# A change to a kernel

A Trainium2 kernel in raw Bass. Each change is traced through the code before it is run; then its result is given, and at the end why.

## The inputs

From the reference program:

~~~python
kernel_name = 'mk_conv_preact_d2_conv_nchw64_r2_238195'
~~~

The reference program's inputs, by name, type and shape:

~~~text
x: float32 [4, 32, 128, 128]
L0_conv_W_in: float32 [255, 32]
L0_conv_W_dw: float32 [85, 1, 3, 3]
L0_conv_fft_weight: float32 [85, 1, 1, 8, 5]
L0_conv_W_out: float32 [32, 85]
L1_conv_W_in: float32 [255, 32]
L1_conv_W_dw: float32 [85, 1, 3, 3]
L1_conv_fft_weight: float32 [85, 1, 1, 8, 5]
L1_conv_W_out: float32 [32, 85]
~~~

## The kernel

This version passes the check below. Parts that the changes do not touch are left out, as marked.

~~~python
from contextlib import ExitStack
import numpy as np
import concourse.bass as bass
import concourse.mybir as mybir
F32 = mybir.dt.float32
F16 = mybir.dt.float16
I32 = mybir.dt.int32
ALU = mybir.AluOpType
ACT = mybir.ActivationFunctionType
AX = mybir.AxisListType
LAYERS = 2
B, C, H, W = 4, 32, 128, 128
HID = 85
P = 8
Q = 4
BW = W // Q
TH, TW = 16, 8
PIX = TH * TW
STRIPS = BW // TW
TPS = H // TH
TPI = STRIPS * TPS
LT = B * TPI
TILES = LAYERS * LT
ALL = LAYERS * B * STRIPS
SC = (H + 2) * TW
SW = H * TW
IW = H * BW
GC = Q * HID
XS = 16.0
WS = 32.0
BS = 256.0
US = 1 / 128
SS = XS * WS
EPS = 1e-5
HI, LO = 0, 1
LEAD = 3
DRAIN = 4
WARM = 32
OUT = 4
KH = P * (P // 2 + 1)
A, BB, T = range(3)
KINDS = 3
GROUPS = [((HI, 0, HI), (HI, 1, HI)),
# ... lines 44 to 46 left out
PASSES = [(A, -1), (A, 0), (A, 1), (BB, -1), (BB, 0), (BB, 1), (T, -1)]
NPASS = len(PASSES)
ORDER = (0, 1, -1)
PROJECTIONS = 3
TAPS = 11
PLACED = PROJECTIONS + TAPS
PAIRS_HI = [(k, q) for k in (0, 1, 3) for q in range(Q)]
PAIRS_LO = [(2, q) for q in range(Q)]
THIRDS = [(k, q) for q in range(Q) for k in range(3)]
PIECES = ((0, 72), (72, H))
FIRST_LOADS = [(PAIRS_HI[0::2], PAIRS_LO[0::2], THIRDS[0::3]), (PAIRS_HI[1::2], PAIRS_LO[1::2], THIRDS[1::3]),
               ([], [], THIRDS[2::3])]
STATS = [(0, 0), (0, 1), (1, 0), (0, 2), (1, 1), (0, 3), (1, 2), (1, 3)]
GATHER = {1: 8, 2: 36, 3: 40, 4: 68, 5: 72, 6: 100, 7: 132}
READ, AGGREGATE = 1, 5
SUMMING = {1: range(8), 2: (17, 21, 24, 25, 29, 32, 33, 37), 3: (49, 53, 56, 57, 61, 64, 65, 69)}
def build(nc, x_in, edges_in, w_raw, w_fft, w_out, basis, inverse, squares, fold, sums, y_out):
    ctx = ExitStack()
    with ctx:
        def sb(name, shape, dt=F32):
            return ctx.enter_context(nc.sbuf_tensor(name, shape, dt))
        def sem(name):
            return ctx.enter_context(nc.semaphore(name))
# ... lines 70 to 73 left out
        parts = [sb(f"parts{i}", [128, 2, 3, SC], F16) for i in range(2)]
        stack = [sb(f"stack{i}", [128, KINDS, Q, SC], F16) for i in range(2)]
        yo = [sb(f"yo{i}", [128, SW]) for i in range(2)]
        edge = [yo[0][:, :].rearrange("p (b s h) -> p b s h", b=B, s=2), edge1]
        bas = sb("bas", [128, 2, 128], F16)
        inv = sb("inv", [128, 2, 128], F16)
        squares_sb = sb("squares_sb", [128, 2, 128])
        id32, same = squares_sb[:, 0, :], squares_sb[:, 1, :]
        own = sb("own", [128, Q])
        apart = sb("apart", [128, Q, 2 * STRIPS * 6])
        fold_sb = sb("fold_sb", [KH, 128])
        raw = [sb(f"raw{i}", [128, 12 * HID]) for i in range(LAYERS)]
        win = [r[:, 0:3 * HID] for r in raw]
        wdw = [r[:, 3 * HID:] for r in raw]
        fft = [sb(f"fft{i}", [KH, HID]) for i in range(LAYERS)]
        vh = sb("vh", [128, 9, HID], F16)
        vl = sb("vl", [128, 9, HID], F16)
        wh = sb("wh", [128, 3 * HID], F16)
# ... lines 92 to 99 left out
        cw = [sb(f"cw{i}", [128, NPASS, HID], F16) for i in range(LAYERS)]
        pw = [sb(f"pw{i}", [128, 2, HID], F16) for i in range(LAYERS)]
# ... lines 102 to 104 left out
        osc = [sb(f"osc{i}", [128, 1]) for i in range(LAYERS)]
        st = [sb(f"st{i}", [128, 2 * STRIPS, 6]) for i in range(LAYERS)]
        gathered = sb("gathered", [128, Q, 2 * STRIPS * 6])
        inside = sb("inside", [128, 2])
        mv = sb("mv", [128, len(STATS), 2])
        ve = sb("ve", [128, 1])
        power = sb("power", [128, 1])
        nr = sb("nr", [128, 3])
        rstd = sb("rstd", [128, len(STATS)])
        rstd_edge = sb("rstd_edge", [128, len(STATS), 2])
        table = sb("table", [128, 1])
        uh = sb("uh", [128, 2, GC], F16)
        ul = sb("ul", [128, 2, GC], F16)
        g = sb("g", [128, 2, GC])
        y32 = sb("y32", [128, 2, GC])
        yh = sb("yh", [128, 2, GC], F16)
        yl = sb("yl", [128, 2, GC], F16)
        f = sb("f", [128, 2, GC])
        ft = sb("ft", [HID, 2 * OUT, Q, 128])
        def bank(name):
            return ctx.enter_context(nc.psum_tensor(name, [128, 512], F32))
        ps_s = [bank("ps_s0"), bank("ps_s1")]
        ps_u = [bank("ps_u0"), bank("ps_u1")]
        ps_g, ps_z, ps_ft, ps_o = (bank(n) for n in ("ps_g", "ps_z", "ps_ft", "ps_o"))
        turned = [ps_g[0:3, 0:128], ps_o[0:3, 0:128]]
        folded = [ps_u[0][:, 0:HID], ps_o[:, 128:128 + HID]]
        everywhere = [ps_z[:, 0:3], ps_o[:, 256:259]]
        s_id = sem("s_id")
        s_basis = sem("s_basis")
# ... lines 134 to 147 left out
        s_weff = sem("s_weff")
        s_chain = sem("s_chain")
        s_projection = sem("s_projection")
        s_taps = sem("s_taps")
# ... lines 152 to 172 left out
        s_xn = sem("s_xn")
        s_xh = sem("s_xh")
        s_xl = sem("s_xl")
        s_stk = [[sem(f"s_stk_{kind}{i}") for kind in ("pairs", "thirds")] for i in range(2)]
        s_first = [[[sem(f"s_first_{by}_{kind}_{i}") for kind in ("pairs", "thirds")] for by in ("sp", "pool", "act")]
                   for i in range(len(PIECES))]
        s_u = sem("s_u")
        s_uh = sem("s_uh")
        s_ul = sem("s_ul")
        s_z = sem("s_z")
        s_y = sem("s_y")
        s_yh = sem("s_yh")
        s_yl = sem("s_yl")
        s_gate = sem("s_gate")
        s_gelu = sem("s_gelu")
        s_s = sem("s_s")
# ... lines 189 to 195 left out
        def need(eng, semaphore, value):
            if value > 0:
                eng.wait_ge(semaphore, value)
        def steps():
            return range(-LEAD, TILES + DRAIN)
        def live(i, offset):
            return 0 <= i + offset < TILES
        def layer(tile):
            return tile // LT
        def place(strip):
            return strip // (B * STRIPS), strip // STRIPS % B, strip % STRIPS
        def staged(i, parts_of_a_strip):
            if i < 0:
                at = 2 * (i + LEAD)
                return 1, [p for p in parts_of_a_strip.values() if at <= p < at + 2 or i == -1 and p > at]
            strip, at = i // TPS + 2, i % TPS
            return strip, [parts_of_a_strip[at]] if at in parts_of_a_strip and strip < ALL else []
        def norms(strip):
            return strip + 3 + 2 * (strip // STRIPS) + (1 if strip % STRIPS < STRIPS - 1 else 2)
        def splits(strip, n):
            return len(ORDER) * (strip + 1) + n + 1
        def load_pair(eng, strip, load, loaded, a=0, z=SC):
            k, q = load
            (part, dx, _), (part2, dx2, _) = GROUPS[k]
            src = parts[strip % 2][C * q:C * q + C, part, dx + 1:dx2 + 2, a:z]
            if dx2 == dx:
                src = src.broadcast_to([C, 2, z - a])
            eng.dma_start(stack[strip % 2][C * k:C * k + C, A:BB + 1, q, a:z], src).then_inc(loaded, 16)
        def load_third(eng, strip, load, loaded, a=0, z=SC):
            k, q = load
            z = min(z, SC - TW * k)
            eng.dma_start(stack[strip % 2][C * k:C * k + C, T, q, a:z],
                          parts[strip % 2][C * q:C * q + C, LO, 0, a + TW * k:z + TW * k]).then_inc(loaded, 16)
        def load_strip(eng, strip):
# ... lines 230 to 237 left out
            for load in PAIRS_LO:
                load_pair(eng, strip, load, s_stk[strip % 2][0])
            eng.wait_ge(s_xl, splits(strip, ORDER.index(-1)))
            for load in THIRDS:
                load_third(eng, strip, load, s_stk[strip % 2][1])
        def load_piece(eng, piece, by):
            (hi, lo, thirds), loaded = FIRST_LOADS[by], s_first[piece][by]
            first, last = PIECES[piece]
            a, z = (TW * (1 + first) if first else 0), (TW * (1 + last) if last < H else SC)
            before = len(ORDER) * piece
            for k in (0, 1, 3):
                _, (_, dx, _) = GROUPS[k]
                eng.wait_ge(s_xh, before + ORDER.index(dx) + 1)
                for load in hi:
                    if load[0] == k:
                        load_pair(eng, 0, load, loaded[0], a, z)
            eng.wait_ge(s_xl, before + ORDER.index(1) + 1)
            for load in lo:
                load_pair(eng, 0, load, loaded[0], a, z)
            eng.wait_ge(s_xl, before + ORDER.index(-1) + 1)
            for load in thirds:
                load_third(eng, 0, load, loaded[1], a - 2 * TW if a else 0, z - 2 * TW if z < SC else SC)
        def store(sp, strip):
            at = (strip - B * STRIPS) * SW
            sp.wait_ge(s_res, (strip + 1) * TPS // OUT)
            sp.dma_start(y_out[:, at:at + SW], yo[strip % 2][:, :]).then_inc(s_out[strip % 2], 16)
        @block.sync
        def _(sp):
# ... lines 266 to 278 left out
            sp.dma_start(raw[1][:, :], w_raw[1]).then_inc(s_w[1], 16)
            sp.dma_start(fft[1][:, :], w_fft[1]).then_inc(s_w[1], 16)
            load_image(1)
            for piece in range(len(PIECES)):
                load_piece(sp, piece, 0)
            for strip in range(1, ALL):
                load_strip(sp, strip)
                if strip == 1:
                    sp.dma_start(edge[0][:, 1:B, :, :], edges_in[:, 1:B, :, :]).then_inc(s_edge_in[1], 16)
                    load_image(2)
                if strip == 4:
# ... lines 290 to 297 left out
        def _(pe):
# ... lines 299 to 306 left out
            def spread_out(l, everywhere):
                pe.wait_ge(s_spread, l + 1)
                mm(everywhere, ones[:, :], spread[:, l, :], start=True, stop=True).then_inc(s_top, 1)
# ... lines 310 to 313 left out
            spread_out(0, everywhere[0])
            pe.wait_ge(s_basis, 32)
            pe.wait_ge(s_wo, 16 * LAYERS)
            pe.wait_ge(s_xl, len(ORDER))
            for k in range(WARM):
                mm(ps_ft[:, 0:256], bas[:, 0, :], inv[:, :, :].rearrange("p a n -> p (a n)"), start=True, stop=True)
            def pixels(kind, i, q, dy, rows=128):
                at = TW * (1 + TH * (i % TPS) + dy)
                return stack[(i // TPS) % 2][0:rows, kind, q, at:at + PIX]
            def conv(i, q):
                w = cw[layer(i)]
                for m, (kind, dy) in enumerate(PASSES):
                    rows = 3 * C if kind == T else 128
                    mm(ps_s[i % 2][:, HID * q:HID * (q + 1)], pixels(kind, i, q, dy, rows), w[0:rows, m, :],
                       start=(q == 0 and m == 0), stop=False)
            def project(bank, which, i, bands):
                for q in bands:
                    t = mm(bank[:, HID * q:HID * (q + 1)], pixels(A, i, q, 0), pw[layer(i)][:, which, :],
                           start=(q == 0), stop=(q == Q - 1))
                return t
            def stacks_loaded(tile, kind):
                def count(loads):
                    return 16 * (len(loads[0] + loads[1]), len(loads[2]))[kind]
                strip = tile // TPS
                if strip == 0:
                    for by, loads in enumerate(FIRST_LOADS):
                        need(pe, s_first[tile // (TPS // 2)][by][kind], count(loads))
                else:
                    pe.wait_ge(s_stk[strip % 2][kind], (strip + 1) // 2 * count((PAIRS_HI, PAIRS_LO, THIRDS)))
            def begins(tile):
                return tile % TPS == 0 or tile == TPS // 2
            def conv_begins(i):
                if begins(i):
                    stacks_loaded(i, 1)
                if i % LT == 0:
                    pe.wait_ge(s_projection, PROJECTIONS * (layer(i) + 1))
                    pe.wait_ge(s_taps, TAPS * (layer(i) + 1))
            for i in steps():
                if i == -1:
                    weights(1, turned[1], folded[1])
                if i == 1:
                    spread_out(1, everywhere[1])
                if i > 0 and live(i, 0):
                    need(pe, s_f, i - 1)
# ... lines 358 to 377 left out
                    o.then_inc(s_o, 1)
                if live(i, 0):
                    need(pe, s_gelu, i)
                    project(ps_g, 1, i, range(Q // 2))
                    if i > 0:
                        conv(i, 1)
                if live(i, 3):
                    if begins(i + 3):
                        stacks_loaded(i + 3, 0)
                    if (i + 3) % LT == 0:
                        pe.wait_ge(s_projection, PROJECTIONS * (layer(i + 3) + 1))
                        pe.wait_ge(s_weff, layer(i + 3) + 1)
                    need(pe, s_uh, i + 2)
                    need(pe, s_ul, i + 2)
                    project(ps_u[(i + 3) % 2], 0, i + 3, range(Q)).then_inc(s_u, 1)
                if live(i, 0):
                    project(ps_g, 1, i, range(Q // 2, Q)).then_inc(s_gate, 1)
                    conv(i, 2)
                if i == -1:
                    conv_begins(0)
                    conv(0, 0)
                    conv(0, 1)
                if live(i, 2):
                    k = i % 2
                    need(pe, s_uh, i + 3)
                    need(pe, s_y, i + 2)
                    mm(ps_z[:, 0:GC], bas[:, 0, :], uh[:, k, :], start=True, stop=False)
                    mm(ps_z[:, 0:GC], bas[:, 1, :], uh[:, k, :], start=False, stop=False)
                    need(pe, s_ul, i + 3)
                    mm(ps_z[:, 0:GC], bas[:, 0, :], ul[:, k, :], start=False, stop=True).then_inc(s_z, 1)
                if live(i, 0):
                    conv(i, 3)
                    s, k = ps_s[i % 2], i % 2
# ... lines 411 to 416 left out
        def _(act):
# ... lines 418 to 420 left out
            def hi_of_projection(l):
                act.wait_ge(s_scaled, l + 1)
                need(act, s_projection, PROJECTIONS * l)
                need(act, s_wl, l)
                nc.scalar.activation(wh[:, :], win[l], ACT.Copy).then_inc(s_wh, 1)
            def hi_of_taps(l):
                act.wait_ge(s_merged, l + 1)
                need(act, s_taps, TAPS * l)
                need(act, s_vl, l)
                nc.scalar.activation(vh[:, :, :].rearrange("p t o -> p (t o)"), wdw[l], ACT.Copy).then_inc(s_vh, 1)
            def rows(group):
                return slice(C * group, C * group + C)
# ... lines 433 to 447 left out
            def placing(l, n):
                if n < PROJECTIONS:
                    projection(l, n)
                elif n < PROJECTIONS + 8:
                    taps(l, (n - PROJECTIONS) // 4, (n - PROJECTIONS) % 4)
                else:
                    third(l, n - PROJECTIONS - 8)
            def hi(strip, dx, rows):
                nc.scalar.activation(
                    parts[strip % 2][:, HI, 1 + dx, TW:TW + SW].rearrange("p (r w) -> p r w", w=TW)[:, rows],
                    xn[:, rows, 1 + dx:1 + dx + TW], ACT.Copy).then_inc(s_xh, 1)
            def hi_part(strip, dx):
                act.wait_ge(s_xn, norms(strip))
                if dx == ORDER[0]:
                    need(act, s_s, (strip - 2) * TPS + 1)
                hi(strip, dx, slice(0, H))
            def hi_piece(piece):
                act.wait_ge(s_xn, 2 * piece + 2)
                for dx in ORDER:
                    hi(0, dx, slice(*PIECES[piece]))
            act.wait_ge(s_table, 1)
            nc.scalar.activation(table[:, :], table[:, :], ACT.Gelu)
            act.wait_ge(s_zero, 4 + LAYERS)
            hi_piece(0)
            hi_of_projection(0)
            hi_of_taps(0)
            hi_piece(1)
            load_piece(act, 0, 2)
            for n in (*range(PROJECTIONS), *range(PLACED - 3, PLACED)):
                placing(0, n)
            load_piece(act, 1, 2)
            for i in steps():
                if i < 0:
                    for part in staged(i, {1: 1, 3: 3, 5: 5})[1]:
                        hi_part(1, ORDER[part // 2])
                if live(i, -2):
                    need(act, s_ftp, i - 1)
                    need(act, s_o, (i - 2 - 2 * OUT) // OUT + 1)
                    nc.scalar.activation(ft[:, (i - 2) % (2 * OUT), :, :].rearrange("p q n -> p (q n)"), ps_ft[0:HID, 0:Q * 128],
                                         ACT.Copy).then_inc(s_ft, 1)
                if live(i, 3):
                    k = (i + 3) % 2
                    need(act, s_u, i + 4)
                    need(act, s_z, i + 2)
                    nc.scalar.activation(uh[:, k, :], ps_u[k][:, 0:GC], ACT.Copy, scale=US).then_inc(s_uh, 1)
                if live(i, 0):
                    need(act, s_gate, i + 1)
                    need(act, s_f, i - 1)
                    nc.scalar.activation(g[:, i % 2, :], ps_g[:, 0:GC], ACT.Gelu,
                                         scale=gsc[layer(i)][:, 0:1]).then_inc(s_gelu, 1)
                if live(i, 2):
                    need(act, s_y, i + 3)
                    need(act, s_s, i + 1)
                    nc.scalar.activation(yh[:, i % 2, :], y32[:, i % 2, :], ACT.Copy).then_inc(s_yh, 1)
                strip, mine = staged(i, {1: 1, 3: 3, 5: 5})
                if i >= 0:
                    for part in mine:
                        hi_part(strip, ORDER[part // 2])
                if i == 54:
                    hi_of_projection(1)
                if i == 58:
                    hi_of_taps(1)
                if 71 <= i <= 120 and i % TPS in (0, TPS - 1):
                    placing(1, 2 * ((i + 1) // TPS - 9) + (i % TPS == 0))
        @block.gpsimd
        def _(pool):
            nc.gpsimd.memset(power[:, :], -0.5).then_inc(s_power, 1)
            pool.wait_ge(s_power, 1)
            nc.gpsimd.memset(edge[1][:, :, :, :], 0.0).then_inc(s_cleared, 1)
            def send(e):
# ... lines 518 to 543 left out
            for piece in range(len(PIECES)):
                load_piece(pool, piece, 1)
            for i in steps():
                if live(i, 2):
                    k = i % 2
                    need(pool, s_s, i + 1)
                    need(pool, s_yh, i + 3)
                    nc.gpsimd.tensor_tensor(yl[:, k, :], y32[:, k, :], yh[:, k, :], ALU.subtract).then_inc(s_yl, 1)
                for e, at in GATHER.items():
                    if i == at:
# ... lines 554 to 566 left out
        def _(dve):
            links = [0]
            v = nc.vector
            def link(ins):
                links[0] += 1
                ins.then_inc(s_chain, 1)
                dve.wait_ge(s_chain, links[0])
# ... lines 574 to 584 left out
            def scales(l):
                dve.wait_ge(s_top, l + 1)
                every = everywhere[l]
                v.tensor_scalar(tops[:, l, 0:1], every[:, 0:1], 1e-30, None, ALU.max)
                link(v.tensor_reduce(tops[:, l, 1:2], every[:, 1:3], AX.X, ALU.max))
                link(v.tensor_scalar(tops[:, l, 1:2], tops[:, l, 1:2], 1e-30, None, ALU.max))
                link(v.tensor_scalar(p2[:, l, :].bitcast(I32), tops[:, l, :].bitcast(I32), 0x7F800000, None,
                                     ALU.bitwise_and))
                link(v.reciprocal(ip2[:, l, :], p2[:, l, :]))
                v.tensor_scalar(gsc[l][:, :], p2[:, l, 0:1], 1.0 / SS, None, ALU.mult)
                v.tensor_scalar(osc[l][:, :], p2[:, l, 0:1], p2[:, l, 1:2], 1.0 / SS, ALU.mult, ALU.mult)
# ... lines 596 to 603 left out
            def lo_of_projection(l):
                dve.wait_ge(s_wh, l + 1)
                need(dve, s_projection, PROJECTIONS * l)
                v.tensor_tensor(wl[:, :], win[l], wh[:, :], ALU.subtract).then_inc(s_wl, 1)
# ... lines 608 to 612 left out
            def spectrum(l):
                dve.wait_ge(s_fold, l + 1)
                v.tensor_scalar(weff[l][:, :], folded[l], ip2[:, l, 1:2], 1.0 / (BS * BS * US),
                                ALU.mult, ALU.mult).then_inc(s_weff, 1)
            def first_taps():
                dve.wait_ge(s_vl, 1)
                for kind in (A, BB):
                    for k in range(4):
                        _, dx, part = GROUPS[k][kind]
                        v.tensor_copy(cw[0][C * k:C * k + C, 3 * kind:3 * kind + 3, :],
                                      (vh, vl)[part][C * k:C * k + C, dx + 1::3, :]).then_inc(s_taps, 1)
            def image_stats(b, n):
                rows = H // (2 * STRIPS)
                if b == 0:
                    dve.wait_ge(s_x0[n // 2], 16)
                elif n == 0:
                    dve.wait_ge(s_x[b], 16)
                    if b == 1:
                        dve.wait_ge(s_apart, 1)
                    else:
                        dve.wait_ge(s_sent, 16 * STATS.index((0, b - 1)))
                last = v.bn_stats(st[0][:, n, :], x[:, b, rows * n:rows * n + rows, :].rearrange("p r w -> p (r w)"))
                if n == 2 * STRIPS - 1:
                    if b == 0:
                        link(last)
                    else:
                        last.then_inc(s_st, 1)
# ... lines 640 to 673 left out
            NORMALIZING = [(aggregate, variance), (refine, refine_more), (inverse_root, edge_root)]
# ... lines 675 to 689 left out
            def norm(strip):
                l, b, _ = place(strip)
                dve.wait_ge(s_norm, STATS.index((l, b)) + 1)
                dve.wait_ge(s_xl, splits(strip - 1, len(ORDER) - 1))
                normalize(strip, slice(0, H))
            def norm_piece(piece):
                dve.wait_ge(s_norm, 1)
                normalize(0, slice(*PIECES[piece]))
            def lo(strip, dx, rows):
                part = parts[strip % 2][:, :, 1 + dx, TW:TW + SW].rearrange("p a (r w) -> p a r w", w=TW)
                v.tensor_tensor(part[:, LO, rows], xn[:, rows, 1 + dx:1 + dx + TW], part[:, HI, rows],
                                ALU.subtract).then_inc(s_xl, 1)
            def lo_part(strip, dx):
                dve.wait_ge(s_xn, norms(strip))
                dve.wait_ge(s_xh, splits(strip, ORDER.index(dx)))
                lo(strip, dx, slice(0, H))
            def lo_piece(piece):
                dve.wait_ge(s_xn, 2 * piece + 2)
                for dx in ORDER:
                    dve.wait_ge(s_xh, len(ORDER) * piece + ORDER.index(dx) + 1)
                    lo(0, dx, slice(*PIECES[piece]))
            v.memset(table[:, :], 0.0).then_inc(s_table, 1)
            v.memset(ones[:, :], 1.0)
            link(v.memset(amax[:, :, :], 0.0))
            for i in range(2):
                v.memset(parts[i][:, :, :, 0:TW], 0.0).then_inc(s_zero, 1)
                v.memset(parts[i][:, :, :, SC - TW:SC], 0.0).then_inc(s_zero, 1)
            for l in range(LAYERS):
# ... lines 718 to 722 left out
            for q in range(Q):
                last = v.memset(own[C * q:C * q + C, q:q + 1], 1.0)
            link(last)
            for n in range(2 * STRIPS):
                image_stats(0, n)
            part_bands()
            maxima(0)
# ... lines 730 to 735 left out
            edge_root(0)
            norm_piece(0)
            scales(0)
            scale(0)
            merge(0)
            lo_piece(0)
            norm_piece(1)
            lo_of_projection(0)
            lo_of_taps(0)
            lo_piece(1)
            first_taps()
            spectrum(0)
            for i in steps():
                if live(i, -1):
                    k = (i - 1) % 2
# ... lines 751 to 769 left out
                def split_beside():
                    strip, mine = staged(i, {0: 0, 2: 2, 4: 4, 6: 6})
                    for part in mine:
                        if part == 0:
                            norm(strip)
                        else:
                            lo_part(strip, ORDER[part // 2 - 1])
                if i >= -1 or i == -LEAD:
                    split_beside()
                if live(i, 3):
                    k = (i + 3) % 2
                    need(dve, s_uh, i + 4)
                    need(dve, s_z, i + 2)
                    v.scalar_tensor_tensor(ul[:, k, :], ps_u[k][:, 0:GC], US, uh[:, k, :],
                                           ALU.mult, ALU.subtract).then_inc(s_ul, 1)
                if live(i, 2):
                    k = i % 2
                    need(dve, s_z, i + 3)
                    need(dve, s_yl, i + 1)
                    v.tensor_tensor(y32[:, k, :].rearrange("p (q o) -> p q o", q=Q),
                                    ps_z[:, 0:GC].rearrange("p (q o) -> p q o", q=Q),
                                    weff[layer(i + 2)][:, None, :].broadcast_to([128, Q, HID]),
                                    ALU.mult).then_inc(s_y, 1)
                if i == -2:
                    split_beside()
                if i == -LEAD:
                    maxima(1)
                if i == -1:
                    turned_maxima(1)
                if i == 2:
                    scales(1)
                    spectrum(1)
                for b, beside in SUMMING.items():
# ... lines 803 to 805 left out
                    if 0 <= i - at - AGGREGATE < len(NORMALIZING):
                        for piece in NORMALIZING[i - at - AGGREGATE]:
                            piece(e)
                for piece, at in ((scale, 53), (merge, 57), (lo_of_projection, 61), (lo_of_taps, 65)):
                    if i == at:
                        piece(1)
def fourier():
# ... lines 813 to 831 left out
def constants():
# ... lines 833 to 839 left out
        hi = m.astype(np.float16)
# ... lines 841 to 845 left out
    return {"basis": np.stack(split(full), 1), "inverse": np.stack(split(full.T), 1), "squares": np.stack([np.eye(128), np.tile(np.eye(C), (Q, Q))], 1).astype(np.float32),
            "fold": fold}
def kernel(**inputs):
# ... lines 849 to 855 left out
    for l in range(LAYERS):
        raw = {k: np.asarray(inputs[f"L{l}_conv_{k}"]) for k in ("W_in", "W_dw", "fft_weight", "W_out")}
        w_in = np.tile(raw["W_in"].T, (Q, 1))
# ... lines 859 to 864 left out
    ap = {k: nc.dram_tensor("in_" + k, a.shape, mybir.dt.from_np(a.dtype), kind="ExternalInput").ap()
          for k, a in arrays.items()}
    y = nc.dram_tensor("out_y", (Q * C, B * IW), F32, kind="ExternalOutput").ap()
    sums = [nc.dram_tensor(f"sums{e}", (128, 2 * STRIPS * 6), F32, kind="Internal").ap() for e in range(len(STATS))]
# ... lines 869 to 874 left out
~~~

## The check

Each version is built for the chip and then run in the instruction-level simulator with its race detector on. The run must end, and the outputs must be finite and agree with the reference within bounds. A version can fail by a data race, a semaphore race, a deadlock, NaN or inf, wrong values, a read of memory that it has not written, or a refusal by the build. The simulator fills memory that was never written with NaN and refuses most reads of bytes that still belong to an earlier tile. The race detector takes semaphore waits and drains, with what follows from them, as order. Queue order serves between TensorE's matmuls and transposes, except in the row-tile case below; on another engine it does not order a compute instruction's write after an earlier compute instruction's read, whatever the distance. It also counts as data races, when nothing orders them, two engines on one PSUM bank and 32-partition quadrant, reads included; two matmuls from different row tiles of one tiling mode into one bank and quadrant; and two Pool instructions in which different Q7 cores both read or both write the same 16 partitions, the cores being counted from each operand's start partition. A wait on an engine's compute instruction covers its earlier compute instructions. Most reads of SBUF or PSUM bytes last written under another tensor's name are refused, padding included.

## Change 1, to the kernel above

~~~diff
--- before.py
+++ after.py
@@ -33,10 +33,13 @@
 SS = XS * WS
 EPS = 1e-5
 HI, LO = 0, 1
-LEAD = 3
+LEAD = 2
 DRAIN = 4
-WARM = 32
+WARM = (6, 4, 8, 4, 6)
 OUT = 4
+PAIR, GROUP = 2, 4
+PAIRS, GROUPS_OF_TILES = TILES // PAIR, TILES // GROUP
+SPECTRA = (0, 0, 1)
 KH = P * (P // 2 + 1)
 A, BB, T = range(3)
 KINDS = 3
@@ -54,12 +57,13 @@
 PAIRS_LO = [(2, q) for q in range(Q)]
 THIRDS = [(k, q) for q in range(Q) for k in range(3)]
 PIECES = ((0, 72), (72, H))
-FIRST_LOADS = [(PAIRS_HI[0::2], PAIRS_LO[0::2], THIRDS[0::3]), (PAIRS_HI[1::2], PAIRS_LO[1::2], THIRDS[1::3]),
-               ([], [], THIRDS[2::3])]
+FIRST_LOADS = [[(PAIRS_HI[0::2], PAIRS_LO[0::2], THIRDS[0::3]), (PAIRS_HI[1::2], PAIRS_LO[1::2], THIRDS[1::3]),
+                ([], [], THIRDS[2::3])],
+               [(PAIRS_HI[i::2], PAIRS_LO[i::2], THIRDS[i::2]) for i in range(2)]]
 STATS = [(0, 0), (0, 1), (1, 0), (0, 2), (1, 1), (0, 3), (1, 2), (1, 3)]
 GATHER = {1: 8, 2: 36, 3: 40, 4: 68, 5: 72, 6: 100, 7: 132}
 READ, AGGREGATE = 1, 5
-SUMMING = {1: range(8), 2: (17, 21, 24, 25, 29, 32, 33, 37), 3: (49, 53, 56, 57, 61, 64, 65, 69)}
+SUMMING = {1: range(8), 2: (17, 21, 25, 26, 29, 33, 34, 37), 3: (49, 53, 57, 61, 65, 66, 69, 70)}
 def build(nc, x_in, edges_in, w_raw, w_fft, w_out, basis, inverse, squares, fold, sums, y_out):
     ctx = ExitStack()
     with ctx:
@@ -77,15 +81,16 @@
         edge = [yo[0][:, :].rearrange("p (b s h) -> p b s h", b=B, s=2), edge1]
         bas = sb("bas", [128, 2, 128], F16)
         inv = sb("inv", [128, 2, 128], F16)
+        id16 = sb("id16", [128, 128], F16)
         squares_sb = sb("squares_sb", [128, 2, 128])
         id32, same = squares_sb[:, 0, :], squares_sb[:, 1, :]
         own = sb("own", [128, Q])
-        apart = sb("apart", [128, Q, 2 * STRIPS * 6])
-        fold_sb = sb("fold_sb", [KH, 128])
-        raw = [sb(f"raw{i}", [128, 12 * HID]) for i in range(LAYERS)]
+        turned_results = sb("turned_results", [128, 2 * OUT * Q * 128])
+        raw = [turned_results[:, 0:12 * HID], yo[1][:, 0:12 * HID]]
+        last = turned_results[0:KH, (2 * OUT - 1) * Q * 128:]
+        fold_sb, fft = last[:, 0:128], [last[:, 128 + HID * i:128 + HID * (i + 1)] for i in range(LAYERS)]
         win = [r[:, 0:3 * HID] for r in raw]
         wdw = [r[:, 3 * HID:] for r in raw]
-        fft = [sb(f"fft{i}", [KH, HID]) for i in range(LAYERS)]
         vh = sb("vh", [128, 9, HID], F16)
         vl = sb("vl", [128, 9, HID], F16)
         wh = sb("wh", [128, 3 * HID], F16)
@@ -105,6 +110,7 @@
         osc = [sb(f"osc{i}", [128, 1]) for i in range(LAYERS)]
         st = [sb(f"st{i}", [128, 2 * STRIPS, 6]) for i in range(LAYERS)]
         gathered = sb("gathered", [128, Q, 2 * STRIPS * 6])
+        apart = gathered
         inside = sb("inside", [128, 2])
         mv = sb("mv", [128, len(STATS), 2])
         ve = sb("ve", [128, 1])
@@ -113,21 +119,21 @@
         rstd = sb("rstd", [128, len(STATS)])
         rstd_edge = sb("rstd_edge", [128, len(STATS), 2])
         table = sb("table", [128, 1])
-        uh = sb("uh", [128, 2, GC], F16)
-        ul = sb("ul", [128, 2, GC], F16)
+        xt = sb("xt", [128, PAIR, 2, 128], F16)
+        xf = sb("xf", [128, 2, 2, GROUP * 128], F16)
+        xs = sb("xs", [3 * C, 2, Q, GROUP * 128], F16)
         g = sb("g", [128, 2, GC])
         y32 = sb("y32", [128, 2, GC])
         yh = sb("yh", [128, 2, GC], F16)
         yl = sb("yl", [128, 2, GC], F16)
         f = sb("f", [128, 2, GC])
-        ft = sb("ft", [HID, 2 * OUT, Q, 128])
+        ft = turned_results[0:HID, :].rearrange("p (t q n) -> p t q n", q=Q, n=128)
         def bank(name):
             return ctx.enter_context(nc.psum_tensor(name, [128, 512], F32))
         ps_s = [bank("ps_s0"), bank("ps_s1")]
-        ps_u = [bank("ps_u0"), bank("ps_u1")]
-        ps_g, ps_z, ps_ft, ps_o = (bank(n) for n in ("ps_g", "ps_z", "ps_ft", "ps_o"))
+        ps_xt, ps_x, ps_g, ps_z, ps_ft, ps_o = (bank(n) for n in ("ps_xt", "ps_x", "ps_g", "ps_z", "ps_ft", "ps_o"))
         turned = [ps_g[0:3, 0:128], ps_o[0:3, 0:128]]
-        folded = [ps_u[0][:, 0:HID], ps_o[:, 128:128 + HID]]
+        folded = [ps_z[:, 8:8 + HID], ps_o[:, 128:128 + HID]]
         everywhere = [ps_z[:, 0:3], ps_o[:, 256:259]]
         s_id = sem("s_id")
         s_basis = sem("s_basis")
@@ -176,9 +182,14 @@
         s_stk = [[sem(f"s_stk_{kind}{i}") for kind in ("pairs", "thirds")] for i in range(2)]
         s_first = [[[sem(f"s_first_{by}_{kind}_{i}") for kind in ("pairs", "thirds")] for by in ("sp", "pool", "act")]
                    for i in range(len(PIECES))]
-        s_u = sem("s_u")
-        s_uh = sem("s_uh")
-        s_ul = sem("s_ul")
+        s_id16 = sem("s_id16")
+        s_xt_made = sem("s_xt_made")
+        s_xt = sem("s_xt")
+        s_dft = sem("s_dft")
+        s_xfh = sem("s_xfh")
+        s_xfl = sem("s_xfl")
+        s_xs_first = [[sem(f"s_xs_first_{by}_{h}") for by in ("sp", "pool", "act")] for h in range(2)]
+        s_xs = [sem(f"s_xs{i}") for i in range(2)]
         s_z = sem("s_z")
         s_y = sem("s_y")
         s_yh = sem("s_yh")
@@ -205,9 +216,6 @@
         def place(strip):
             return strip // (B * STRIPS), strip // STRIPS % B, strip % STRIPS
         def staged(i, parts_of_a_strip):
-            if i < 0:
-                at = 2 * (i + LEAD)
-                return 1, [p for p in parts_of_a_strip.values() if at <= p < at + 2 or i == -1 and p > at]
             strip, at = i // TPS + 2, i % TPS
             return strip, [parts_of_a_strip[at]] if at in parts_of_a_strip and strip < ALL else []
         def norms(strip):
@@ -241,7 +249,7 @@
             for load in THIRDS:
                 load_third(eng, strip, load, s_stk[strip % 2][1])
         def load_piece(eng, piece, by):
-            (hi, lo, thirds), loaded = FIRST_LOADS[by], s_first[piece][by]
+            (hi, lo, thirds), loaded = FIRST_LOADS[piece][by], s_first[piece][by]
             first, last = PIECES[piece]
             a, z = (TW * (1 + first) if first else 0), (TW * (1 + last) if last < H else SC)
             before = len(ORDER) * piece
@@ -251,12 +259,30 @@
                 for load in hi:
                     if load[0] == k:
                         load_pair(eng, 0, load, loaded[0], a, z)
+            if piece == 0:
+                for q in range(Q):
+                    load_spectrum(eng, 0, q, s_xs_first[0][by], (by,))
             eng.wait_ge(s_xl, before + ORDER.index(1) + 1)
             for load in lo:
                 load_pair(eng, 0, load, loaded[0], a, z)
             eng.wait_ge(s_xl, before + ORDER.index(-1) + 1)
             for load in thirds:
                 load_third(eng, 0, load, loaded[1], a - 2 * TW if a else 0, z - 2 * TW if z < SC else SC)
+        def turns_at(p):
+            return PAIR * p - 12 if p >= 8 else p - 4
+        def leaves_at(h):
+            return turns_at(2 * h + 1) + 2
+        def loads_at(h, q):
+            return 4 * h - 6 + q if h > 2 else (3, 3, 4, 4)[q]
+        turning = {turns_at(p): p for p in range(4, PAIRS)}
+        transforming = {turns_at(p) + 1: p for p in range(4, PAIRS)}
+        leaving = {leaves_at(h): h for h in range(2, GROUPS_OF_TILES)}
+        def load_spectrum(eng, h, q, loaded, rows=range(3)):
+            need(eng, s_z, GROUP * (h - 1))
+            for k in rows:
+                eng.wait_ge((s_xfh, s_xfl)[SPECTRA[k]], h + 1)
+                eng.dma_start(xs[C * k:C * k + C, h % 2, q, :],
+                              xf[C * q:C * q + C, h % 2, SPECTRA[k], :]).then_inc(loaded, 16)
         def store(sp, strip):
             at = (strip - B * STRIPS) * SW
             sp.wait_ge(s_res, (strip + 1) * TPS // OUT)
@@ -281,6 +307,8 @@
             load_image(1)
             for piece in range(len(PIECES)):
                 load_piece(sp, piece, 0)
+            for q in (0, 1):
+                load_spectrum(sp, 1, q, s_xs_first[1][0])
             for strip in range(1, ALL):
                 load_strip(sp, strip)
                 if strip == 1:
@@ -314,9 +342,37 @@
             spread_out(0, everywhere[0])
             pe.wait_ge(s_basis, 32)
             pe.wait_ge(s_wo, 16 * LAYERS)
-            pe.wait_ge(s_xl, len(ORDER))
-            for k in range(WARM):
-                mm(ps_ft[:, 0:256], bas[:, 0, :], inv[:, :, :].rearrange("p a n -> p (a n)"), start=True, stop=True)
+            pe.wait_ge(s_id16, 1)
+            def warm(n):
+                for _ in range(n):
+                    mm(ps_ft[:, 0:256], bas[:, 0, :], inv[:, :, :].rearrange("p a n -> p (a n)"), start=True, stop=True)
+            def turn(p):
+                strip = PAIR * p // TPS
+                pe.wait_ge(s_xl, (1 if p < 2 else 1 + len(ORDER)) if strip == 0 else splits(strip, 0))
+                need(pe, s_xt, p)
+                for j in range(PAIR):
+                    at = TW + PIX * ((PAIR * p + j) % TPS)
+                    for part in (HI, LO):
+                        col = 128 * (2 * j + part)
+                        m = mm(ps_xt[:, col:col + 128], parts[strip % 2][:, part, 1, at:at + PIX], id16[:, :],
+                               start=True, stop=True)
+                m.then_inc(s_xt_made, 1)
+            def transform(p):
+                pe.wait_ge(s_xt, p + 1)
+                if p % 2 == 0:
+                    need(pe, s_xfh, p // 2)
+                    need(pe, s_xfl, p // 2)
+                for j in range(PAIR):
+                    out = ps_x[:, 128 * ((PAIR * p + j) % GROUP):128 * ((PAIR * p + j) % GROUP) + 128]
+                    mm(out, xt[:, j, HI, :], bas[:, 0, :], start=True, stop=False)
+                    mm(out, xt[:, j, HI, :], bas[:, 1, :], start=False, stop=False)
+                    m = mm(out, xt[:, j, LO, :], bas[:, 0, :], start=False, stop=True)
+                m.then_inc(s_dft, 1)
+            for p in range(4):
+                turn(p)
+                warm(WARM[p])
+                transform(p)
+            warm(WARM[4])
             def pixels(kind, i, q, dy, rows=128):
                 at = TW * (1 + TH * (i % TPS) + dy)
                 return stack[(i // TPS) % 2][0:rows, kind, q, at:at + PIX]
@@ -326,17 +382,26 @@
                     rows = 3 * C if kind == T else 128
                     mm(ps_s[i % 2][:, HID * q:HID * (q + 1)], pixels(kind, i, q, dy, rows), w[0:rows, m, :],
                        start=(q == 0 and m == 0), stop=False)
-            def project(bank, which, i, bands):
+            def gate(i, bands):
                 for q in bands:
-                    t = mm(bank[:, HID * q:HID * (q + 1)], pixels(A, i, q, 0), pw[layer(i)][:, which, :],
+                    t = mm(ps_g[:, HID * q:HID * (q + 1)], pixels(A, i, q, 0), pw[layer(i)][:, 1, :],
                            start=(q == 0), stop=(q == Q - 1))
                 return t
+            def spectra_loaded(h):
+                if h == 0:
+                    for by in range(3):
+                        pe.wait_ge(s_xs_first[0][by], 16 * Q)
+                elif h == 1:
+                    for by in range(2):
+                        pe.wait_ge(s_xs_first[1][by], 16 * 2 * 3)
+                else:
+                    pe.wait_ge(s_xs[h % 2], 16 * 3 * Q * (h // 2))
             def stacks_loaded(tile, kind):
                 def count(loads):
                     return 16 * (len(loads[0] + loads[1]), len(loads[2]))[kind]
                 strip = tile // TPS
                 if strip == 0:
-                    for by, loads in enumerate(FIRST_LOADS):
+                    for by, loads in enumerate(FIRST_LOADS[tile // (TPS // 2)]):
                         need(pe, s_first[tile // (TPS // 2)][by][kind], count(loads))
                 else:
                     pe.wait_ge(s_stk[strip % 2][kind], (strip + 1) // 2 * count((PAIRS_HI, PAIRS_LO, THIRDS)))
@@ -344,14 +409,15 @@
                 return tile % TPS == 0 or tile == TPS // 2
             def conv_begins(i):
                 if begins(i):
+                    stacks_loaded(i, 0)
                     stacks_loaded(i, 1)
                 if i % LT == 0:
                     pe.wait_ge(s_projection, PROJECTIONS * (layer(i) + 1))
                     pe.wait_ge(s_taps, TAPS * (layer(i) + 1))
             for i in steps():
-                if i == -1:
+                if i == 3:
                     weights(1, turned[1], folded[1])
-                if i == 1:
+                if i == 4:
                     spread_out(1, everywhere[1])
                 if i > 0 and live(i, 0):
                     need(pe, s_f, i - 1)
@@ -378,33 +444,32 @@
                     o.then_inc(s_o, 1)
                 if live(i, 0):
                     need(pe, s_gelu, i)
-                    project(ps_g, 1, i, range(Q // 2))
+                    gate(i, range(Q // 2))
                     if i > 0:
                         conv(i, 1)
-                if live(i, 3):
-                    if begins(i + 3):
-                        stacks_loaded(i + 3, 0)
-                    if (i + 3) % LT == 0:
-                        pe.wait_ge(s_projection, PROJECTIONS * (layer(i + 3) + 1))
-                        pe.wait_ge(s_weff, layer(i + 3) + 1)
-                    need(pe, s_uh, i + 2)
-                    need(pe, s_ul, i + 2)
-                    project(ps_u[(i + 3) % 2], 0, i + 3, range(Q)).then_inc(s_u, 1)
+                if i in turning:
+                    turn(turning[i])
                 if live(i, 0):
-                    project(ps_g, 1, i, range(Q // 2, Q)).then_inc(s_gate, 1)
+                    gate(i, range(Q // 2, Q)).then_inc(s_gate, 1)
                     conv(i, 2)
                 if i == -1:
                     conv_begins(0)
                     conv(0, 0)
                     conv(0, 1)
                 if live(i, 2):
-                    k = i % 2
-                    need(pe, s_uh, i + 3)
+                    if (i + 2) % LT == 0:
+                        pe.wait_ge(s_projection, PROJECTIONS * (layer(i + 2) + 1))
+                        pe.wait_ge(s_weff, layer(i + 2) + 1)
+                    if (i + 2) % GROUP == 0:
+                        spectra_loaded((i + 2) // GROUP)
                     need(pe, s_y, i + 2)
-                    mm(ps_z[:, 0:GC], bas[:, 0, :], uh[:, k, :], start=True, stop=False)
-                    mm(ps_z[:, 0:GC], bas[:, 1, :], uh[:, k, :], start=False, stop=False)
-                    need(pe, s_ul, i + 3)
-                    mm(ps_z[:, 0:GC], bas[:, 0, :], ul[:, k, :], start=False, stop=True).then_inc(s_z, 1)
+                    col = 128 * ((i + 2) % GROUP)
+                    for q in range(Q):
+                        z = mm(ps_z[:, HID * q:HID * (q + 1)], xs[:, (i + 2) // GROUP % 2, q, col:col + 128],
+                               pw[layer(i + 2)][0:3 * C, 0, :], start=(q == 0), stop=(q == Q - 1))
+                    z.then_inc(s_z, 1)
+                if i in transforming:
+                    transform(transforming[i])
                 if live(i, 0):
                     conv(i, 3)
                     s, k = ps_s[i % 2], i % 2
@@ -461,54 +526,71 @@
                 if dx == ORDER[0]:
                     need(act, s_s, (strip - 2) * TPS + 1)
                 hi(strip, dx, slice(0, H))
-            def hi_piece(piece):
-                act.wait_ge(s_xn, 2 * piece + 2)
-                for dx in ORDER:
-                    hi(0, dx, slice(*PIECES[piece]))
             act.wait_ge(s_table, 1)
             nc.scalar.activation(table[:, :], table[:, :], ACT.Gelu)
             act.wait_ge(s_zero, 4 + LAYERS)
-            hi_piece(0)
+            def turned_over(p):
+                act.wait_ge(s_xt_made, p + 1)
+                need(act, s_dft, p)
+                nc.scalar.activation(xt[:, :, :, :].rearrange("p a b n -> p (a b n)"), ps_xt[:, :],
+                                     ACT.Copy).then_inc(s_xt, 1)
+            def hi_of_spectrum(h):
+                act.wait_ge(s_dft, 2 * h + 2)
+                need(act, s_z, GROUP * (h - 2) + 1)
+                nc.scalar.activation(xf[:, h % 2, 0, :], ps_x[:, :], ACT.Copy, scale=US).then_inc(s_xfh, 1)
+            act.wait_ge(s_xn, 2)
+            hi(0, ORDER[0], slice(*PIECES[0]))
+            hi(0, ORDER[1], slice(*PIECES[0]))
+            turned_over(0)
             hi_of_projection(0)
+            hi(0, ORDER[2], slice(*PIECES[0]))
+            turned_over(1)
             hi_of_taps(0)
-            hi_piece(1)
+            hi_of_spectrum(0)
+            for n in range(PROJECTIONS):
+                placing(0, n)
+            act.wait_ge(s_xn, 4)
+            hi(0, ORDER[0], slice(*PIECES[1]))
             load_piece(act, 0, 2)
-            for n in (*range(PROJECTIONS), *range(PLACED - 3, PLACED)):
+            turned_over(2)
+            for n in (6, 10, 11, 12, 13):
                 placing(0, n)
-            load_piece(act, 1, 2)
+            turned_over(3)
+            hi(0, ORDER[1], slice(*PIECES[1]))
+            hi_of_spectrum(1)
+            hi(0, ORDER[2], slice(*PIECES[1]))
             for i in steps():
-                if i < 0:
-                    for part in staged(i, {1: 1, 3: 3, 5: 5})[1]:
-                        hi_part(1, ORDER[part // 2])
+                if i in leaving:
+                    hi_of_spectrum(leaving[i])
                 if live(i, -2):
                     need(act, s_ftp, i - 1)
                     need(act, s_o, (i - 2 - 2 * OUT) // OUT + 1)
                     nc.scalar.activation(ft[:, (i - 2) % (2 * OUT), :, :].rearrange("p q n -> p (q n)"), ps_ft[0:HID, 0:Q * 128],
                                          ACT.Copy).then_inc(s_ft, 1)
-                if live(i, 3):
-                    k = (i + 3) % 2
-                    need(act, s_u, i + 4)
-                    need(act, s_z, i + 2)
-                    nc.scalar.activation(uh[:, k, :], ps_u[k][:, 0:GC], ACT.Copy, scale=US).then_inc(s_uh, 1)
                 if live(i, 0):
                     need(act, s_gate, i + 1)
                     need(act, s_f, i - 1)
                     nc.scalar.activation(g[:, i % 2, :], ps_g[:, 0:GC], ACT.Gelu,
                                          scale=gsc[layer(i)][:, 0:1]).then_inc(s_gelu, 1)
+                if i in turning:
+                    turned_over(turning[i])
                 if live(i, 2):
                     need(act, s_y, i + 3)
                     need(act, s_s, i + 1)
                     nc.scalar.activation(yh[:, i % 2, :], y32[:, i % 2, :], ACT.Copy).then_inc(s_yh, 1)
+                if i < 0:
+                    for dx in (ORDER[0:1], ORDER[1:])[i + LEAD]:
+                        hi_part(1, dx)
                 strip, mine = staged(i, {1: 1, 3: 3, 5: 5})
                 if i >= 0:
                     for part in mine:
                         hi_part(strip, ORDER[part // 2])
                 if i == 54:
                     hi_of_projection(1)
-                if i == 58:
+                if i == 55:
                     hi_of_taps(1)
-                if 71 <= i <= 120 and i % TPS in (0, TPS - 1):
-                    placing(1, 2 * ((i + 1) // TPS - 9) + (i % TPS == 0))
+                if 70 <= i <= 119 and i % TPS in (TPS - 2, TPS - 1):
+                    placing(1, 2 * ((i + 2) // TPS - 9) + (i % TPS == TPS - 1))
         @block.gpsimd
         def _(pool):
             nc.gpsimd.memset(power[:, :], -0.5).then_inc(s_power, 1)
@@ -544,6 +626,12 @@
             for piece in range(len(PIECES)):
                 load_piece(pool, piece, 1)
             for i in steps():
+                if i in (-1, 0):
+                    load_spectrum(pool, 1, i + 3, s_xs_first[1][1])
+                for h in ((i + 3) // GROUP, (i + 6) // GROUP):
+                    for q in range(Q):
+                        if 2 <= h < GROUPS_OF_TILES and loads_at(h, q) == i:
+                            load_spectrum(pool, h, q, s_xs[h % 2])
                 if live(i, 2):
                     k = i % 2
                     need(pool, s_s, i + 1)
@@ -616,11 +704,12 @@
                                 ALU.mult, ALU.mult).then_inc(s_weff, 1)
             def first_taps():
                 dve.wait_ge(s_vl, 1)
-                for kind in (A, BB):
-                    for k in range(4):
-                        _, dx, part = GROUPS[k][kind]
-                        v.tensor_copy(cw[0][C * k:C * k + C, 3 * kind:3 * kind + 3, :],
-                                      (vh, vl)[part][C * k:C * k + C, dx + 1::3, :]).then_inc(s_taps, 1)
+                for part, groups in ((vh, slice(0, 3 * C)), (vl, slice(C, 2 * C))):
+                    last = v.tensor_copy(cw[0][groups, 0:6, :].rearrange("p (k t) o -> p k t o", k=2),
+                                         part[groups, :, :].rearrange("p (t d) o -> p d t o", d=3)[:, 1:3, :, :])
+                    if part is vh:
+                        link(last)
+                last.then_inc(s_taps, 6)
             def image_stats(b, n):
                 rows = H // (2 * STRIPS)
                 if b == 0:
@@ -703,11 +792,15 @@
                 dve.wait_ge(s_xn, norms(strip))
                 dve.wait_ge(s_xh, splits(strip, ORDER.index(dx)))
                 lo(strip, dx, slice(0, H))
-            def lo_piece(piece):
+            def lo_piece(piece, *shifts):
                 dve.wait_ge(s_xn, 2 * piece + 2)
-                for dx in ORDER:
+                for dx in shifts:
                     dve.wait_ge(s_xh, len(ORDER) * piece + ORDER.index(dx) + 1)
                     lo(0, dx, slice(*PIECES[piece]))
+            def lo_of_spectrum(h):
+                dve.wait_ge(s_xfh, h + 1)
+                v.scalar_tensor_tensor(xf[:, h % 2, 1, :], ps_x[:, :], US, xf[:, h % 2, 0, :],
+                                       ALU.mult, ALU.subtract).then_inc(s_xfl, 1)
             v.memset(table[:, :], 0.0).then_inc(s_table, 1)
             v.memset(ones[:, :], 1.0)
             link(v.memset(amax[:, :, :], 0.0))
@@ -723,6 +816,8 @@
             for q in range(Q):
                 last = v.memset(own[C * q:C * q + C, q:q + 1], 1.0)
             link(last)
+            dve.wait_ge(s_id, 16)
+            v.tensor_copy(id16[:, :], id32).then_inc(s_id16, 1)
             for n in range(2 * STRIPS):
                 image_stats(0, n)
             part_bands()
@@ -736,15 +831,18 @@
             edge_root(0)
             norm_piece(0)
             scales(0)
+            lo_piece(0, ORDER[0])
             scale(0)
+            lo_piece(0, ORDER[1])
             merge(0)
-            lo_piece(0)
+            lo_of_projection(0)
+            lo_piece(0, ORDER[2])
+            lo_of_spectrum(0)
             norm_piece(1)
-            lo_of_projection(0)
+            lo_piece(1, ORDER[0])
+            spectrum(0)
             lo_of_taps(0)
-            lo_piece(1)
             first_taps()
-            spectrum(0)
             for i in steps():
                 if live(i, -1):
                     k = (i - 1) % 2
@@ -774,14 +872,10 @@
                             norm(strip)
                         else:
                             lo_part(strip, ORDER[part // 2 - 1])
-                if i >= -1 or i == -LEAD:
+                if i == 0:
+                    lo_part(1, ORDER[2])
+                if i >= 0:
                     split_beside()
-                if live(i, 3):
-                    k = (i + 3) % 2
-                    need(dve, s_uh, i + 4)
-                    need(dve, s_z, i + 2)
-                    v.scalar_tensor_tensor(ul[:, k, :], ps_u[k][:, 0:GC], US, uh[:, k, :],
-                                           ALU.mult, ALU.subtract).then_inc(s_ul, 1)
                 if live(i, 2):
                     k = i % 2
                     need(dve, s_z, i + 3)
@@ -791,12 +885,19 @@
                                     weff[layer(i + 2)][:, None, :].broadcast_to([128, Q, HID]),
                                     ALU.mult).then_inc(s_y, 1)
                 if i == -2:
-                    split_beside()
-                if i == -LEAD:
+                    lo_of_spectrum(1)
+                    lo_piece(1, *ORDER[1:])
+                    norm(1)
+                if i == -1:
+                    lo_part(1, ORDER[0])
+                    lo_part(1, ORDER[1])
+                if i in leaving:
+                    lo_of_spectrum(leaving[i])
+                if i == 1:
                     maxima(1)
-                if i == -1:
+                if i == 3:
                     turned_maxima(1)
-                if i == 2:
+                if i == 5:
                     scales(1)
                     spectrum(1)
                 for b, beside in SUMMING.items():
@@ -806,7 +907,7 @@
                     if 0 <= i - at - AGGREGATE < len(NORMALIZING):
                         for piece in NORMALIZING[i - at - AGGREGATE]:
                             piece(e)
-                for piece, at in ((scale, 53), (merge, 57), (lo_of_projection, 61), (lo_of_taps, 65)):
+                for piece, at in ((scale, 50), (merge, 54), (lo_of_projection, 58), (lo_of_taps, 62)):
                     if i == at:
                         piece(1)
 def fourier():
~~~

### Trace

1. The diff in order.
- Constants: `LEAD = 2`, `WARM` becomes a tuple, and `PAIR`, `GROUP` and `SPECTRA` are new. `FIRST_LOADS` is per piece and `SUMMING` moves.
- SBUF: `id16`, `xt`, `xf` and `xs` are added. `raw[0]`, `fold_sb`, `fft` and `ft` share `turned_results`. `raw[1]` lies in `yo[1]`, and `apart` is `gathered`.
- PSUM: `ps_xt` and `ps_x` replace `ps_u`. `folded[0]` goes to `ps_z[:, 8:93]`.
- Semaphores: `s_id16`, `s_xt_made`, `s_xt`, `s_dft`, `s_xfh`, `s_xfl`, `s_xs_first` and `s_xs` replace `s_u`, `s_uh` and `s_ul`.
- DMA: `load_spectrum` runs inside `load_piece`, on SP for h=1, and on Pool.
- PE: `turn`, `transform`, `gate`, and a z made from `xs`.
- ACT: `turned_over`, `hi_of_spectrum`, and a new prologue order.
- DVE: `lo_of_spectrum`, two-copy `first_taps`, and a new prologue order.

2. Shared storage. Does `ft` overwrite weights still in use? `raw[0]` covers columns 0..1019, which are `ft` slots 0 and 1. Slot 0 is first written by ACT at i=2, after `need(act, s_ftp, i - 1)`. That depends on PE work fed by DVE's results for tile 0, and DVE issues those after `lo_of_taps(0)`. `fold_sb` and `fft` sit at columns 3584 up, in slot 7, which ACT writes for tile 7 at i=9. `weights(1, ...)` runs on PE at i=3, before the PE work for tile 7. The names agree: `turned_results` both times. The bodies of `weights` and `maxima` are left out, and nothing rests on them. `raw[1]` in `yo[1]` is last read around i=62, while `store` takes `yo` only from strip 16 (i≥128). Closed as far as printed.

3. PSUM hand-over. `turn(p)` writes `ps_xt` after `need(pe, s_xt, p)`, and ACT reads it after `s_xt_made` ≥ p+1. `xt` is rewritten after `need(act, s_dft, p)`. `ps_x` is rewritten for even p after `s_xfh` and `s_xfl` ≥ p//2. ACT and DVE both read `ps_x`, but `dve.wait_ge(s_xfh, h + 1)` puts DVE second. `folded[0]` and `everywhere[0]` share `ps_z`; the first z waits for `s_weff`, which follows both DVE reads. Closed.

4. Prologue deadlock? DVE `lo_piece(0, ORDER[0])` needs `s_xh` 1 and gives `s_xl` 1. PE `turn(0)` follows, then ACT `turned_over(0)`, then `hi_of_projection(0)` after DVE `scale(0)`. DVE `lo_of_projection(0)` needs `wh`. ACT's third `hi` and `turned_over(1)` come next, and `hi_of_spectrum(0)` needs `s_dft` 2, which depends only on `s_xl` 1. DVE `lo_of_spectrum(0)` then passes. `turn(2)` needs `s_xl` 4, from `lo_piece(1, ORDER[0])`, whose `s_xh` 4 ACT issues after three placings. At i=-2 DVE makes y32 for tile 0 before `lo_of_spectrum(1)`, and the z of tile 0 waits only on group 0. No cycle appears.

5. Taps count. `last.then_inc(s_taps, 6)` and ACT's five placings (6, 10, 11, 12, 13) make 11 = `TAPS`. The two DVE copies are ordered by `link(last)`. An increment of 6 on a compute instruction departs from the unit increment that the Trainium skill's Key Constraints give, but no printed builder line refuses it. It stays a small doubt.

6. First spectra. For h=0 each issuer loads one k for four q: 64 = `16 * Q`. For h=1, SP takes q=0,1 and Pool at i=-1,0 takes q=2,3 (`i + 3` = 2, 3): 96 each = `16 * 2 * 3`. Both counts agree.

7. Steady spectra on Pool. The loop is `for h in ((i + 3) // GROUP, (i + 6) // GROUP):` with the test `loads_at(h, q) == i`. The two candidates form a tuple, so can they be equal while the test holds?
- h=2: loads fall at i=3,3,4,4. At i=3 the candidates are 1, 2; at i=4 they are 1, 2. Each q is issued once.
- h=3: `4 * h - 6 + q` gives i=6, 7, 8, 9. At i=6 the candidates are 2, 3; at 7 they are 2, 3; at 8 they are 2, 3. At i=9 they are 12//4=3 and 15//4=3.
So at i=9 the body runs twice with h=3, and `loads_at(3, 3) == 9` holds both times. `load_spectrum(pool, 3, 3, s_xs[1])` is issued twice.
- Middle trip h=30: q=3 at i=117, 120//4=30 and 123//4=30. Twice again.
- Last, h=63: q=3 at i=249, 252//4=63 and 255//4=63. Twice.

8. Does anything order the two copies? Each call does `need(eng, s_z, GROUP * (h - 1))` = 8 and waits on `s_xfh`/`s_xfl` ≥ 4. The second call's waits are the same and already met. Nothing between them waits on `s_xs[1]`. Both write `xs[C * k:C * k + C, 1, 3, :]` for k=0,1,2. The DMA page of the Trainium skill says that two DMAs through one engine or queue are not ordered in their writes and that the completion semaphore is the ordering to use. Two writes to the same SBUF bytes are therefore unordered. The values are equal, but a detector that goes by accesses still counts them.

9. Consequence for the wait. `spectra_loaded(3)` waits `s_xs[1]` ≥ `16 * 3 * Q * 1` = 192, while 15 DMAs add 240. The 192 can be met with copies still in flight, so PE's z for tile 12 at i=10 may read `xs` while a duplicate writes it, and different increments can meet the wait. This is a second fault of the same origin. It is met at PE's i=10, after Pool has issued the duplicate at i=9.

10. Slot reuse otherwise: group h overwrites h-2 after `s_z` ≥ 4(h-1), which covers tile 4(h-2)+3. Pool's lead is fine: `s_z` 8 is given at PE's i=5, before i=6. Closed.

11. Weighing. The doubled `load_spectrum` for q=3 is certain on every schedule from h=3 on. What it breaks first is write against write in `xs`, by two DMAs that nothing orders; the surplus on `s_xs` against PE's wait follows. Values would likely come out right, since both copies carry the same bytes. The forecast is a data race on `xs`, with the semaphore race as the alternative label.

Verdict before the run: it fails with a data race (chance of passing: 7 in 100).

### Result

The version failed with a data race.

~~~text
RaceCondition: Single-core race (core 0)
WRITE(parts0) without proper synchronization with prior op READ(parts0) that updates s_first_sp_pairs_1 to 48, but this WRITE only waited on s_first_sp_pairs_1 >= 0. The prior op is SDMA packets on HWDGE queue of SP (qSPDynamicHW) engines 0,1,2,3,4,5,6,7,8,9,10,11,12,13,14,15 (#31 on engine 0).
Prior Instruction I-94 :  SP DMACopy wait:S[s_xh]>=5 out=[dt.float16@stack0_set+399944:[[12480, 32], [4160, 2], [1, 456]]] in=[dt.float16@parts0_set+1624:[[6240, 32], [1040, 2], [1, 456]]] queue=qSPDynamicHW mode=Copy oob_is_err=True cce_op=AluOpType.bypass single_packet=False ant_dge_precooked=False  update:S[s_first_sp_pairs_1]+=16
Current Instruction I-16473 : ACT Activation wait:S[s_s]>=1 out=[dt.float16@parts0_set+1048:[[6240, 128], [1, 1024]]] in=[dt.float32@xn_set+1:[[1280, 128], [10, 128], [1, 8]], 0, 1, 0] func=ActivationFunctionType.Copy  update:S[s_xh]++1
~~~

## Trying a fix

ACT's I-16473 is `hi_part(2, 0)`: it writes the HI plane of `parts0` after only `s_s` >= 1. The prior read, SP's I-94, is the third piece-1 pair load, hence 48. Tile 0 waits only for piece 0's loads; piece 1 begins at tile `TPS // 2` = 4. Formerly ACT's `need(act, s_u, i + 4)` at i=1 covered tile 4's projection, so also piece 1's pairs. The change removed that wait and moved `stacks_loaded(i, 0)` into `conv_begins`. Raising the `s_s` count to 5 would deadlock, since tile 4 needs ACT's later work. ACT must therefore await both issuers' piece-1 pair semaphores; DVE's LO writes follow through `s_xh`. Separately, step 7's doubled `load_spectrum` remains: `(i + 6) // GROUP` alone finds every h.

~~~diff
--- before.py
+++ after.py
@@ -526,4 +526,7 @@
                 if dx == ORDER[0]:
                     need(act, s_s, (strip - 2) * TPS + 1)
+                    if strip == 2:
+                        for by, loads in enumerate(FIRST_LOADS[1]):
+                            act.wait_ge(s_first[1][by][0], 16 * len(loads[0] + loads[1]))
                 hi(strip, dx, slice(0, H))
             act.wait_ge(s_table, 1)
@@ -629,5 +632,5 @@
                 if i in (-1, 0):
                     load_spectrum(pool, 1, i + 3, s_xs_first[1][1])
-                for h in ((i + 3) // GROUP, (i + 6) // GROUP):
+                for h in ((i + 6) // GROUP,):
                     for q in range(Q):
                         if 2 <= h < GROUPS_OF_TILES and loads_at(h, q) == i:
~~~

Each of SP and Pool issues 6 + 2 pair loads, so ACT waits for 128 on each, the full total. Those loads need only `s_xl` 5, given by DVE at i=-2, so no cycle arises. Groups 2 to 63 are now loaded once per q, 192 increments each, matching `spectra_loaded`. The run stopped early in the steady loop, so later hand-overs, layer 1 and the left-out output lines remain the risk. A pass is more likely than not. Chance of passing: 70 in 100.

The patched version passed the check.

The pass confirms the cause, and the patch cures it; not run on a chip. ACT now waits at i=1 for piece 1's pairs; a PE wait before i=1's `s_gate` increment would serve too. No run tested the Pool hunk alone. "Need only `s_xl` 5" is false: `load_piece` also waits on `s_xh`. "DVE's LO writes follow through `s_xh`" holds against the pairs; thirds have no wait in the patch.

## Why change 1 failed

The deciding rule starts from the Trainium skill's DMA page: of a DMA's completion count only the full one shows that it has finished, so a compute engine may rewrite a DMA's source only behind that count, or behind another wait or a drain from which the DMA's completion follows. Before the change PE's projection of tile 4 carried that count to ACT; tile 0's result needs piece 0 alone. A chip could therefore copy strip 2 data into strip 0's stack if the load were late; not run.

The trace in hindsight. The outcome was reached by a wrong cause: steps 7 to 9 decided it with the doubled `xs` load, and no step follows `parts`, `hi_part` or the removed `s_u` wait.

Step 11 misses the fault that ended the run: its forecast is "a data race on `xs`", and the reported pair is on `parts0`.

Step 4 is false in "depends only on `s_xl` 1": `s_dft` 2 also needs `pe.wait_ge(s_xt, p + 1)`, that is, `s_xt` 2 from `turned_over(1)`. It is also false in "the z of tile 0 waits only on group 0": that z waits on `s_projection` and `s_weff` as well.

Step 9 is false in "after Pool has issued the duplicate at i=9": the first twelve loads of group 3 alone reach 192, so PE may pass its wait before the duplicate is issued.

The doubled load is still a second fault by the code, as steps 7 and 8 count it. The patched version removes it with `for h in ((i + 6) // GROUP,):`, but no run shows it by itself.

Step 2 is false in "nothing rests on them": its closing of `fold_sb` and `fft` at i=3 rests on what `weights` reads, which is not printed.

To carry over. When a change removes a consumer block, list what its waits ordered on other engines: here the deleted `s_u` wait was also what kept ACT from overwriting `parts` while first-strip loads still read it.
